# A change to a kernel

A Trainium2 kernel in raw Bass. Each change is traced through the code before it is run; then its result is given, and at the end why.

## The inputs

From the reference program:

~~~python
kernel_name = 'mk_gnn_resnorm_d4_gnn_r32_dc1c43'
~~~

The reference program's inputs, by name, type and shape:

~~~text
x: float32 [3125, 32]
src: int32 [53125]
dst: int32 [53125]
edge_attr_2: float32 [53125, 2]
L0_gnn_W_gat: float32 [32, 128]
L0_gnn_attn_l: float32 [4, 32]
L0_gnn_attn_r: float32 [4, 32]
L0_gnn_W_ih: float32 [96, 128]
L0_gnn_W_hh: float32 [96, 32]
L0_gnn_b_ih: float32 [96]
L0_gnn_b_hh: float32 [96]
L1_gnn_lambda_max: float32 [1]
L1_gnn_cheb_W: float32 [96, 32]
L1_gnn_cheb_b: float32 [32]
L1_gnn_src_W: float32 [32, 32]
L1_gnn_src_b: float32 [32]
L1_gnn_dst_W: float32 [32, 32]
L1_gnn_dst_b: float32 [32]
L1_gnn_attn: float32 [1, 32]
L2_gnn_weight: float32 [4, 4, 32, 32]
L3_gnn_beta: float32 [1]
~~~

## The kernel

This version passes the check below. Parts that the changes do not touch are left out, as marked.

~~~python
from contextlib import ExitStack
import concourse.bass as bass
from concourse import mybir
F32 = mybir.dt.float32
I32 = mybir.dt.int32
BF16 = mybir.dt.bfloat16
F16 = mybir.dt.float16
U16 = mybir.dt.uint16
ALU = mybir.AluOpType
ACT = mybir.ActivationFunctionType
X_AXIS = mybir.AxisListType.X
BIG = 1.0e30
# ... lines 13 to 16 left out
class Count:
    def __init__(self, n=0):
        self.n = n
        self.reg = None
        self.per = 0
    def up(self, k=1):
        self.n += k
        return self.at()
    def at(self, ahead=0):
        if self.reg is None:
            return self.n + ahead
        return self.reg * self.per + (self.n + ahead)
    def enter(self, reg, per):
        self.reg, self.per, self.first = reg, per, self.n
    def leave(self, turns):
        assert self.n - self.first == self.per, (self.n - self.first, self.per)
        self.n = self.first + self.per * turns
        self.reg = None
def gnn_kernel(nc, x, src, dst, edge_attr, W_gat, attn_l, attn_r, W_ih, W_hh, b_ih, b_hh,
# ... lines 36 to 38 left out
    H = attn_l.shape[0]
    P = 128
    NP = 125
    J = N // NP
    T = E // NP
    L = 25
    CH = T // L
    TURNS = (CH - 5) // 2
    HG = D + 1
    C0 = H * HG + H
    C1 = HG + 1
    W0 = D + 2 * H
    KV, KU = weight.shape[1], weight.shape[0]
    K2 = KU * KV
    CELLS = KU - 1
    CORNERS = 4
    YROW = CELLS * CELLS * CORNERS * D
    assert K2 * D == 512 and KU == KV == 4 and L == J and H * D == P
    assert N == NP * J and E == NP * T and T == CH * L and CH == 2 * TURNS + 5
# ... lines 58 to 62 left out
    SPLINE_ORDER = [("transpose", 0), ("product", 0), ("transpose", 1)] + \
        [step for g in range(2, last + 1) for step in (("transpose", g), ("product", g - 1))] + [("product", last)]
    MID = N // 2
    assert MID <= 2048
    BANK = 512
    LS = 5
    SLOTS = L // LS
# ... lines 70 to 75 stand in the diff
    PAD = 4
    ROUND = float(1 << 23)
    SLOT = 16
    with ExitStack() as ctx:
        def sb(name, shape, dt=F32):
            return ctx.enter_context(nc.sbuf_tensor(name, shape, dt))
        def sem(name):
            return ctx.enter_context(nc.semaphore(name))
# ... lines 84 to 93 left out
        starts4_dram = dram("starts4_dram", (P * T, H))
# ... lines 95 to 99 left out
        same = sb("same", [NP, T])
# ... lines 101 to 119 left out
        rows = sb("rows", [P, 2, L * W0])
        scan = sb("scan", [P, 2, L * C0])
        edges_d = sb("edges_d", [P, T * D])
# ... lines 123 to 146 left out
        first_row = sb("first_row", [P, W0])
# ... lines 148 to 153 left out
        lot_i = sb("lot_i", [P, LOTS], I32)
        lot_f = sb("lot_f", [NP, LOTS])
# ... lines 156 to 163 left out
        w_lr = sb("w_lr", [D, 2 * H])
# ... lines 165 to 176 left out
        ps = ctx.enter_context(nc.psum_tensor("ps", [P, 8, 512], F32))
# ... lines 178 to 186 left out
        vec_done = sem("vec_done")
# ... lines 188 to 195 left out
        cells_made = sem("cells_made")
        products_stored = [sem("products_stored0"), sem("products_stored1")]
        table_stored = sem("table_stored")
# ... lines 199 to 205 stand in the diff
        src_loaded = sem("src_loaded")
        rows_in = [sem("rows_in0"), sem("rows_in1")]
        srcT_made = sem("srcT_made")
# ... lines 209 to 213 left out
        last_hot_ready = sem("last_hot_ready")
        last_hot_begun = sem("last_hot_begun")
        rows_gathered = sem("rows_gathered")
# ... lines 217 to 235 left out
        def chunks(eng, counts, step, between=None):
            before = [c.n for c, per in counts]
            step(0, 0, 0)
            step(1, 1, L)
            if between:
                between()
            counts = [(c, c.n - n if per is None else per) for (c, per), n in zip(counts, before)]
            with eng.Fori(0, TURNS) as turn:
                for c, per in counts:
                    c.enter(turn, per)
                step(2, 0, turn * (2 * L) + 2 * L)
                step(3, 1, turn * (2 * L) + 3 * L)
            for c, per in counts:
                c.leave(TURNS)
            for k in range(CH - 3, CH):
                step(k, k % 2, k * L)
        PASSES = {
            "gat": (tab0_dram, W0, scan0_dram, C0, H),
            "cheb0": (tab_cheb_dram[0], D, scanD_dram, D, 0),
            "cheb1": (tab_cheb_dram[1], D, scanD_dram, D, 0),
            "gatv2": (tab_fsrc_dram, D, scan1_dram, C1, 1),
# ... lines 257 to 263 stand in the diff
            return nodes16[:, :].bitcast(BF16)[:, 0:3 * J * w].rearrange("p (i c) -> p i c", i=3)
        def flat2(t):
            return t[0:NP, :, :].rearrange("p a b -> p (a b)")
        def source_hots(name):
            if name == "gat":
                lots = [flat2(agg), flat2(aggn), flat2(work), flat2(work2)]
            elif name in ("cheb0", "cheb1"):
                lots = [edges_d[0:NP, :]]
            else:
                lots = [flat2(agg), flat2(aggn), smallT[0:NP, :], scan[0:NP, 0, L * C1:], scan[0:NP, 1, L * C1:]]
            n = PE_COLS[name] * NP + PAD
            cut = [a.bitcast(BF16)[:, i * n:(i + 1) * n] for a in lots for i in range(2 * a.shape[1] // n)]
# ... lines 276 to 281 stand in the diff
            return range(cut, n) if half else range(0, cut)
        def scan_views(name):
            C = max(PASSES[name][4], 0) * HG or D
            free = edges_d[0:NP, T * H:] if name == "gat" else bigT[0:NP, :]
            z = [free[:, b * C * L:(b + 1) * C * L].rearrange("p (c t) -> p c t", t=L) for b in range(2)]
            return z, free[:, 2 * C * L:3 * C * L].rearrange("p (c t) -> p c t", t=L), C
        staged = edges_d[:, 0:2 * LS * YROW].rearrange("p (b j c) -> p b j c", b=2, j=LS)
        slots = edges_d[:, 0:SLOTS * LS * CORNERS * D].rearrange("p (s c) -> p s c", s=SLOTS)
        at = 2 * LS * YROW
        basis = edges_d[0:NP, at:at + T * CORNERS].rearrange("p (t k) -> p t k", k=CORNERS)
# ... lines 292 to 297 left out
        def lay(t, at, count):
            return [t.bitcast(BF16)[0:NP, at + i * NA:at + i * NA + N] for i in range(count)]
        hots = [lay(scan[:, :, :].rearrange("p b c -> p (b c)"), 0, 4) + lay(bigT[:, :], 0, 1),
                lay(edges_d[:, :], 2 * SLOTS * LS * CORNERS * D, LS)]
        lot_hots = [h[:, 0:LS * LOTS * NP].rearrange("p (t l c) -> p t l c", t=LS, l=LOTS) for h in hots[0]]
        picked = [h[:, 0:LS * PICKS * 3 * D].rearrange("p (t k c) -> p t k c", t=LS, k=PICKS) for h in hots[1]]
        assert LS * PICKS * 3 * D <= N == LS * LOTS * NP and PICKS * 3 * D <= BANK
        assert 2 * SLOTS * LS * CORNERS * D + LS * NA <= 2 * at
        with nc.Block() as block:
            @block.sync
            def _(sp):
                vec_sync, scanned = Count(), Count()
                lambda_max_row = lambda_max.partition_broadcast(NP)
                sp.dma_start(dst_i[:, :], dst_grid).then_inc(graph_loaded, SLOT)
                sp.dma_start(src_f[:, :].bitcast(I32), src_grid).then_inc(weights_loaded, SLOT)
                sp.dma_start(X[:, :, :].rearrange("p j c -> p (j c)"), nodes(x)).then_inc(x_loaded, SLOT)
# ... lines 314 to 331 left out
                ]:
                    if a is lambda_max_row:
                        sp.wait_ge(tails_cleared, 1)
                        sp.dma_start(src_i[0:NP, :], src_grid).then_inc(src_loaded, SLOT)
                    sp.dma_start(t, a).then_inc(weights_loaded, SLOT)
                for u in range(KU):
                    sp.dma_start(w_spl[:, u * KV:(u + 1) * KV, :], weight[u].rearrange("v f o -> f v o"))\
                        .then_inc(weights_loaded, SLOT)
                sp.wait_ge(scan_cleared, 1)
                sp.dma_start(starts4_dram.rearrange("(p t) c -> p (t c)", t=T), scan[:, 0, 0:T * H])\
                    .then_inc(starts4_cleared, SLOT)
                def store_table(a, t):
                    sp.wait_ge(vec_for_sync, vec_sync.up())
                    sp.dma_start(nodes(a), t).then_inc(table_stored, SLOT)
                def load_edges(a, width, lots):
                    sp.wait_ge(scattered, lots * SLOT)
                    flat = a.rearrange("(p t) c -> p (t c)", t=T)
                    for i, (t0, t1) in enumerate(FILLS):
                        sp.dma_start(edges_d[:, t0 * width:t1 * width], flat[:, t0 * width:t1 * width])\
                            .then_inc(edges_in[i], SLOT)
                def clear_starts():
                    sp.wait_ge(dst_rows_in[J // LS - 1], LS * SLOT)
                    whole = scan[:, :, :].rearrange("p b c -> p (b c)")
                    flat = starts32_dram.rearrange("(p t) c -> p (t c)", t=T)
                    for a in range(0, T * D, 2 * L * C0):
                        sp.dma_start(flat[:, a:a + 2 * L * C0], whole).then_inc(starts32_cleared, SLOT)
                hots_n = Count()
                def run_pass(name, between=None):
# ... lines 360 to 385 stand in the diff
                    store(0, (CH - 1) * L)
                tabf = tab[:, :, :].rearrange("p j c -> p (j c)")
                scatf = scat[:, :, :].rearrange("p j c -> p (j c)")
                sp.wait_ge(srcT_ready, 1)
                TP = T // 5
                sp.dma_start(srcT_dram.rearrange("(i t) p -> t i p", t=TP),
                             src16[0:TP, 0, 0:5 * NP].rearrange("t (i p) -> t i p", i=5)).then_inc(srcT_stored, SLOT)
                store_table(tab0_dram, tabf[:, :])
                sp.wait_ge(srcT_stored, SLOT)
                run_pass("gat", lambda: load_edges(starts4_dram, H, J))
# ... lines 396 to 401 left out
                run_pass("gatv2", lambda: load_edges(starts32_dram, D, 2 * J + 3))
# ... lines 403 to 408 left out
                for g in range(J // LS):
                    sp.wait_ge(group_copied, tile_at[(g + 1) * LS - 1])
                    sp.dma_start(tab_y_dram.rearrange("(p j r) c -> p j (r c)", j=J, r=CELLS * CELLS)
# ... lines 412 to 415 left out
                run_pass("agnn", lambda: load_edges(starts32_dram, D, 3 * J + 4))
                for j in range(0, J, LS):
                    sp.wait_ge(vec_for_sync, vec_sync.up())
                    sp.dma_start(nodes(out)[:, j * D:(j + LS) * D], X[:, j:j + LS, :].rearrange("p j c -> p (j c)"))\
                        .then_inc(out_stored, SLOT)
                sp.wait_ge(out_stored, SLOT * (J // LS))
                for b in range(2):
                    sp.wait_ge(scan_stored[b], len(ORDER) * SLOT * ((CH + 1 - b) // 2))
                sp.wait_ge(table_stored, 7 * SLOT)
                sp.wait_ge(scattered, (3 * J + len(ORDER)) * SLOT)
            @block.gpsimd
            def _(pool):
                vec_pool, used = Count(), Count()
# ... lines 429 to 440 left out
                pool.iota(lot_i[:, :], [[1, LOTS]], base=0, channel_multiplier=LOTS).then_inc(consts_made, 1)
# ... lines 442 to 450 left out
                for i, (t, value) in enumerate((
# ... lines 452 to 466 left out
                def run_pass(name):
                    table, width, scan_dram, C, heads = PASSES[name]
                    n = ORDER.index(name)
# ... lines 470 to 476 stand in the diff
                    for b in range(2):
                        pool.wait_ge(scan_stored[b], stored[b].up(SLOT * ((CH + 1 - b) // 2)))
                    gather(local[:, 0:C], scan_dram, mend_get_i[:, 0:1], local_in)
                    pool.wait_ge(vec_for_pool, vec_pool.up())
                    scatter(scan_dram, mend_put_i[:, 0:1], mended[:, 0:C], E - 1)
                    pool.wait_ge(scattered, put.at())
# ... lines 483 to 485 left out
                for j in range(J):
                    gather(edges_d[:, j * T:(j + 1) * T].bitcast(I32), dst_grid, row_of[:, j:j + 1],
                           dst_rows_in[j // LS])
                pool.wait_ge(table_stored, tables.up(SLOT))
                gather(first_row[:, 0:W0], tab0_dram, first_i[:, 0:1], first_in)
                pool.wait_ge(vec_for_pool, vec_pool.up())
                pool.wait_ge(starts4_cleared, SLOT)
                scatter_starts(starts4_dram, H)
                pool.wait_ge(src_loaded, SLOT)
                run_pass("gat")
# ... lines 496 to 501 left out
                gather(first_row[:, 0:D], tab_fdst_dram, first_i[:, 0:1], first_in)
                run_pass("gatv2")
                pool.iota(nodes16[:, 0:LOTS * NP], [[1, LOTS], [LOTS, NP]], base=0, channel_multiplier=0,
# ... lines 505 to 508 left out
                for n in range(CH * SLOTS):
# ... lines 510 to 517 left out
                gather(first_row[:, 0:D], tab_xn_dram, first_i[:, 0:1], first_in)
                run_pass("agnn")
            @block.tensor
            def _(pe):
                operand, group, copied = Count(), Count(), Count()
                def in_groups(product, groups=GROUPS):
                    for tiles in groups:
# ... lines 525 to 527 left out
                        for a, j in enumerate(tiles):
                            ins = product(ps[:, n % 2, :], a, j)
# ... lines 530 to 533 left out
                def tile_T(t, j):
                    return t[:, j * NP:(j + 1) * NP]
                hots_n, halves = Count(), Count()
# ... lines 537 to 549 stand in the diff
                                        ins = pe.matmul(columns_ps[:, i, 0:PICKS * w],
                                                        hots_[b][lot][:, i * NP:i * NP + P],
                                                        parts_[:, part, at:at + PICKS * w],
# ... lines 553 to 558 stand in the diff
                    gather_rows(name)
                    if heads == 0:
                        pe.wait_ge(rows_turned, (ORDER.index(name) + 1) * CH)
                        pe.matmul(ps[0:NP, 6, 0:C], carry_qp[:, :], scan[0:NP, 0, (L - 1) * C:L * C],
# ... lines 563 to 565 left out
                    for h in range(heads):
                        ins = pe.matmul(ps[0:NP, 6, h * NP:(h + 1) * NP], ones[0:NP, 0:NP], diag[:, h, :],
# ... lines 568 to 570 left out
                    for h in range(heads):
                        ins = pe.transpose(ps[0:NP, 7, h * NP:(h + 1) * NP], cross[:, h * NP:(h + 1) * NP],
# ... lines 573 to 575 left out
                    for h in range(heads):
                        at = (L - 1) * C + h * HG
                        ins = pe.matmul(ps[0:NP, 6, h * HG:(h + 1) * HG], crossT[:, h, :],
                                        scan[0:NP, 0, at:at + HG], start=True, stop=True)
                    ins.then_inc(pe_for_vec, 1)
                def sum_into_sources():
                    picked_n = Count()
                    def turn_of(begin, end):
                        for c in range(SLOTS):
                            pe.wait_ge(slot_picked, picked_n.up())
                            for t in range(LS):
                                for lot in range(LOTS):
                                    ins = pe.matmul(ps[0:NP, lot, 0:PICKS * 3 * D], lot_hots[c][:, t, lot, :],
# ... lines 589 to 593 left out
                    with pe.Fori(0, CH - 2) as turn:
                        picked_n.enter(turn, SLOTS)
                        turn_of(False, False)
                    picked_n.leave(CH - 2)
# ... lines 598 to 600 left out
                pe.matmul(ps[0:NP, 4, 0:NP], ones[0:NP, 0:NP], diag[:, 0, :], start=True, stop=True)
                pe.matmul(ps[0:NP, 4, NP:2 * NP], ones[0:NP, 0:NP], diag[:, 1, :], start=True, stop=True)\
                    .then_inc(pe_for_vec, 1)
                pe.wait_ge(weights_loaded, SLOT * (18 + KU))
                pe.transpose(ps[:, 2, 0:3 * D], w_ih[:, :], ident[0:3 * D, 0:3 * D])
                pe.transpose(ps[:, 2, 3 * D:4 * D], w_gat[:, :], ident[0:D, 0:D])
                pe.transpose(ps[0:D, 3, 0:3 * D], w_hh[:, :], ident[0:3 * D, 0:3 * D]).then_inc(pe_for_vec, 1)
# ... lines 608 to 670 left out
                mend("agnn")
            @block.scalar
            def _(act):
                group, arg, value = Count(), Count(), Count()
                def copy_groups(place, source, func=ACT.Copy, groups=GROUPS):
                    for tiles in groups:
                        bank = ps[:, group.n % 2, :]
# ... lines 678 to 684 left out
                def columns(tiles):
                    return slice(tiles[0] * NP, (tiles[-1] + 1) * NP)
                scanned, stored = Count(), [Count(), Count()]
                gathered = [Count(), Count()]
                filled, taken, dve_hots, last_hots = Count(), Count(), Count(), Count()
                def last_hot(k, b, name):
                    if k >= CH:
                        return
                    hot = source_hots(name)[b][LOTS - 1]
                    act.wait_ge(source_hots_ready, dve_hots.up())
                    nc.scalar.activation(hot, src16[0:NP, b, 0:PE_COLS[name] * NP + PAD], ACT.Square,
                                         bias=last_lot_neg[:, 0:1]).then_inc(last_hot_begun, 1)
                    act.wait_ge(last_hot_begun, last_hots.up())
                    nc.scalar.activation(hot, hot, ACT.Relu, bias=1.0, scale=-1.0).then_inc(last_hot_ready, 1)
                def turn_rows(k, b, C, z):
                    act.wait_ge(chunk_scanned, scanned.up())
                    if stored[b].n or k >= 2:
                        act.wait_ge(scan_stored[b], stored[b].at())
                    stored[b].up(SLOT)
                    rows_ = scan[0:NP, b, 0:L * C].rearrange("p (t c) -> p t c", c=C)
                    n = z.shape[1]
                    return rows_[:, :, 0:n], z.rearrange("p c t -> p t c"), rows_[:, :, n:C]
# ... lines 707 to 716 stand in the diff
                        nc.scalar.activation(z[b][:, at:at + D, :], r[:, :, 0:D].rearrange("p t f -> p f t"),
                                             ACT.Copy).then_inc(rows_flipped, 1)
                        apply(ACT.Exp, rw[:, b, :, 0:heads, :])
                        act.wait_ge(act_for_vec, value.at())
                        nc.scalar.activation(
                            keep.rearrange("p (h g) t -> p h g t", g=HG)[:, :, :, 1:L],
                            rw[:, b, 0, 0:heads, 1:L].unsqueeze(2).broadcast_to([NP, heads, HG, L - 1]),
                            ACT.Copy).then_inc(keep_ready, 1)
                        last_hot(k + 2, b, name)
                        to, of, maxima = turn_rows(k, b, C, z[b])
# ... lines 727 to 734 stand in the diff
                    for k in range(2):
                        last_hot(k, k, name)
                    def step(k, b, t0):
                        act.wait_ge(rows_in[b], gathered[b].up(SLOT * (L - PE_COLS[name])))
                        act.wait_ge(rows_filled, filled.up())
                        taken.up(2)
                        nc.scalar.activation(z[b], rows[0:NP, b, 0:L * D].rearrange("p (t c) -> p c t", c=D),
                                             ACT.Copy).then_inc(rows_used, 1)
                        act.wait_ge(vec_for_act, arg.up())
                        nc.scalar.activation(keep[:, :, 1:L],
                                             samec[:, b, 1:L].unsqueeze(1).broadcast_to([NP, D, L - 1]),
                                             ACT.Copy).then_inc(act_for_vec, 1)
                        value.up()
                        last_hot(k + 2, b, name)
                        to, of, _ = turn_rows(k, b, D, z[b])
                        nc.scalar.activation(to, of, ACT.Copy).then_inc(rows_turned, 1)
                    chunks(act, [(arg, 2), (value, 2), (scanned, 2), (stored[0], SLOT), (stored[1], SLOT),
                                 (gathered[0], None), (gathered[1], None), (filled, 2), (taken, 4), (dve_hots, 2), (last_hots, 2)], step)
                def layer_norm():
                    apply(ACT.Sqrt, nodew[:, 7, :])
                copy_groups(lambda tiles: smallT[0:D, columns(tiles)], lambda bank, n: bank[0:D, 0:n * NP])
                apply(ACT.Sqrt, nodew[:, 4, :])
                act.wait_ge(starts32_cleared, SLOT * (T * D // (2 * L * C0)))
                softmax_pass("gat")
                for group_ in GROUPS:
                    copy_groups(lambda tiles: bigT[:, columns(tiles)], lambda bank, n: bank[:, 0:n * NP],
# ... lines 761 to 771 left out
                for group_ in GROUPS:
                    copy_groups(lambda tiles: bigT[0:3 * D, columns(tiles)], lambda bank, n: bank[0:3 * D, 0:n * NP],
                                groups=[group_])
                    copy_groups(lambda tiles: smallT[0:D, columns(tiles)], lambda bank, n: bank[0:D, 0:n * NP],
# ... lines 776 to 779 left out
                softmax_pass("gatv2")
                blocks_n = 0
                for what, g in SPLINE_ORDER:
# ... lines 783 to 790 left out
                    for j in tiles:
# ... lines 792 to 795 left out
                        to = staged[0:NP, lot % 2, j % LS, :].rearrange("p (v u a b c) -> p v u a b c", v=CELLS, u=CELLS,
# ... lines 797 to 810 left out
                with act.Fori(0, CH - 1) as turn:
                    slots_n.enter(turn, SLOTS)
                    high_parts()
                slots_n.leave(CH - 1)
                layer_norm()
                apply(ACT.Sqrt, nodew[:, 7, :])
                softmax_pass("agnn")
# ... lines 818 to 821 left out
            def _(vec):
                own = Count()
                pe_n, group_n, act_n = Count(), Count(), Count()
                gathered = [Count(), Count()]
                scanned = Count()
                edges_n, first_n, local_n, agg_n = Count(), Count(), Count(), Count()
# ... lines 828 to 834 left out
                halves = Count()
                src16_n = [Count(), Count()]
                making = {"lot": LOTS - 1}
                def start_hots(k, b, name):
                    making.update(lot=0 if k < CH else LOTS - 1, b=b, hots=source_hots(name)[b],
                                  n=PE_COLS[name] * NP + PAD)
                    if k < CH:
                        vec.wait_ge(src16_in[b], src16_n[b].up(SLOT))
                def more_hots(count=1):
                    for lot in range(making["lot"], min(making["lot"] + count, LOTS - 1)):
                        ins = vec.tensor_scalar(making["hots"][lot], src16[0:NP, making["b"], 0:making["n"]],
                                                lot_f[:, lot:lot + 1], None, ALU.is_equal)
                        if lot == LOTS - 2:
                            ins.then_inc(source_hots_ready, 1)
                        making["lot"] = lot + 1
                def make_picks(k, b, t0, name):
                    n = PE_COLS[name]
                    if k < CH:
# ... lines 853 to 864 stand in the diff
                            settle()
                        vec.memset(idle[:, half * 8 + pick:half * 8 + pick + 1], 0.0)
                        ins = vec.copy_predicated(to[:, cols[0]:cols[-1] + 1, 0:w],
                                                  over(picks[:, b, pick, cols[0]:cols[-1] + 1], w),
                                                  columns_ps[0:NP, cols[0]:cols[-1] + 1, pick * w:(pick + 1) * w])
                        if pick < PICKS - 1:
                            ins.then_inc(vec_done, 1)
                    ins.then_inc(half_taken, 1)
                def settle():
                    more_hots()
                    vec.wait_ge(vec_done, own.up())
# ... lines 876 to 878 left out
                vec.memset(rows[0:NP, :, :], 0.0)
                vec.memset(same[:, 0:1], 0.0).then_inc(vec_done, 1)
# ... lines 881 to 892 left out
                vec.tensor_tensor(same[:, 1:T], dst_i[:, 1:T], dst_i[:, 0:T - 1], ALU.is_equal)
                vec.wait_ge(pe_for_vec, pe_n.up())
                firsts, lasts = ps[0:NP, 4, 0:NP], ps[0:NP, 4, NP:2 * NP]
# ... lines 896 to 899 left out
                upto = edges_d[0:NP, 0:J * NP].rearrange("p (j q) -> p j q", j=J)
# ... lines 901 to 959 left out
                vec.tensor_copy(src16[0:TP, 0, 0:4 * NP], ps[0:TP, 6, 0:4 * NP])
                vec.tensor_copy(src16[0:TP, 0, 4 * NP:5 * NP], ps[0:TP, 7, 0:NP]).then_inc(srcT_ready, 1)
                vec.wait_ge(x_loaded, SLOT)
                vec.wait_ge(pe_for_vec, pe_n.up())
                lr = ps[0:NP, 3, 0:J * 2 * H].rearrange("p (j c) -> p j c", j=J)
                vec.tensor_copy(tab[0:NP, :, 0:D], X[:, :, :])
                vec.tensor_copy(scat[0:NP, :, 0:H], lr[:, :, H:2 * H])
# ... lines 967 to 977 left out
                for j in range(J):
                    if j % LS == 0:
                        vec.wait_ge(dst_rows_in[j // LS], LS * SLOT)
                    there = edges_d[0:NP, j * T:(j + 1) * T]
# ... lines 982 to 990 left out
                vec.tensor_copy(nodew[:, PREV, 0:1], ps[0:NP, 4, 2 * NP:2 * NP + 1]).then_inc(vec_done, 1)
# ... lines 992 to 1003 left out
                vec.tensor_copy(start_i[0:NP, :], per_node(TMP)).then_inc(vec_for_pool, 1)
                vec.wait_ge(act_for_vec, act_n.up())
# ... lines 1006 to 1025 stand in the diff
                    rest = rest.rearrange("p (j c) -> p j c", j=J)
                    high, mid, low = (table_parts(name)[:, i, :].rearrange("p (j c) -> p j c", j=J)
                                      for i in range(3))
# ... lines 1029 to 1033 left out
                    vec.tensor_copy(mid, rest).then_inc(vec_done, 1)
                    settle()
                    vec.tensor_tensor(rest, rest, mid, ALU.subtract).then_inc(vec_done, 1)
# ... lines 1037 to 1046 stand in the diff
                    vec.memset(z[1][:, :, L - 1:L], 0.0)
                    vec.memset(keep[:, :, 0:1], 0.0)
                    vec.memset(mrun[:, 1, :, L:L + 1], -BIG).then_inc(vec_done, 1)
                    settle()
                def scan_chunk(z, keep, b):
                    width = min(z[b].shape[1], HG)
                    for c in range(0, z[b].shape[1], width):
                        flat = z[b][:, c:c + width, :].rearrange("p c t -> p (c t)")
                        ins = vec.tensor_tensor_scan(flat, keep[:, c:c + width, :].rearrange("p c t -> p (c t)"), flat,
                                                     0.0, ALU.mult, ALU.add)
                    ins.then_inc(chunk_scanned, 1)
                    scanned.up()
                def softmax_pass(name, logits, fill_width, fill_at):
# ... lines 1060 to 1070 stand in the diff
                        make_picks(k + 1, 1 - b, t0 + L, name)
                        vec.wait_ge(half_taken, halves.at())
                        vec.tensor_scalar(brk[:, :], same[:, bass.ds(t0, L)], -1.0, BIG, ALU.add, ALU.mult)
                        logits(r, t0)
# ... lines 1075 to 1088 left out
                        more_hots(LOTS)
                        vec.wait_ge(act_for_vec, act_n.up())
                        w = rw[:, b, 1, 0:heads, :]
                        vec.wait_ge(rows_flipped, flipped.up())
# ... lines 1093 to 1099 left out
                        used.up()
                        if scanned.n:
                            vec.wait_ge(chunk_scanned, scanned.at())
# ... lines 1103 to 1106 left out
                                                           ALU.mult, ALU.add)
                        ins.then_inc(vec_done, 1)
                        settle()
# ... lines 1110 to 1117 stand in the diff
                    ins.then_inc(vec_for_pe, 1)
                    cr = cross[:, 0:heads * NP].rearrange("p (h q) -> p h q", h=heads)
                    ps6 = ps[0:NP, 6, 0:heads * NP].rearrange("p (h q) -> p h q", h=heads)
# ... lines 1121 to 1137 left out
                    vec.wait_ge(act_for_vec, act_n.up())
# ... lines 1139 to 1144 left out
                    vec.tensor_copy(crossT[:, 0:heads, :],
                                    ps[0:NP, 7, 0:heads * NP].rearrange("p (h q) -> p h q", h=heads))\
                        .then_inc(vec_for_pe, 1)
                    vec.wait_ge(pe_for_vec, pe_n.up())
                    vec.tensor_tensor(mended[0:NP, 0:heads * HG], mended[0:NP, 0:heads * HG],
                                      ps[0:NP, 6, 0:heads * HG], ALU.add).then_inc(vec_for_pool, 1)
                    agg_n.up(LS * SLOT)
                def block_in(m):
                    vec.wait_ge(agg_in[m], agg_n.at())
                def finish_sums():
                    vec.wait_ge(pe_for_vec, pe_n.up())
                    vec.wait_ge(local_in, local_n.up(SLOT))
                    vec.tensor_tensor(mended[0:NP, 0:D], local[0:NP, 0:D], ps[0:NP, 6, 0:D], ALU.add)\
                        .then_inc(vec_for_pool, 1)
                    agg_n.up(LS * SLOT)
                def sum_pass(name):
                    z, keep, n = scan_views(name)
                    start_scans(name)
                    vec.wait_ge(rows_used, used.at())
                    take_half(0, 0, 0, name)
                    def step(k, b, t0):
                        vec.tensor_scalar(samec[:, b, :], same[:, bass.ds(t0, L)], 1.0, None, ALU.mult)\
                            .then_inc(vec_for_act, 1)
                        gathered[b].up(SLOT * (L - PE_COLS[name]))
                        vec.wait_ge(rows_gathered, halves.at(1))
                        start_hots(k + 2, b, name)
                        take_half(k, b, 1, name)
                        vec.wait_ge(half_taken, halves.at())
                        vec.memset(idle[:, 15:16], 0.0).then_inc(rows_filled, 1)
                        used.up()
                        make_picks(k + 1, 1 - b, t0 + L, name)
                        more_hots(LOTS)
                        vec.wait_ge(act_for_vec, act_n.up())
                        vec.wait_ge(chunk_scanned, scanned.at())
                        vec.scalar_tensor_tensor(z[b][:, :, 0], z[1 - b][:, :, L - 1], samec[:, b, 0:1],
                                                 z[b][:, :, 0], ALU.mult, ALU.add).then_inc(vec_done, 1)
                        settle()
                        scan_chunk(z, keep, b)
                        vec.wait_ge(rows_used, used.at(-1))
                        take_half(k + 1, 1 - b, 0, name)
# ... lines 1185 to 1197 left out
                def layer_norm(ready=vec_done, js=ALL):
# ... lines 1199 to 1211 left out
                    vec.wait_ge(act_for_vec, act_n.up())
# ... lines 1213 to 1217 left out
                used, kept, flipped = Count(), Count(), Count()
# ... lines 1219 to 1221 left out
                def gat_logits(r, t0):
                    ed = edges_d[0:NP, bass.ds(t0 * H, L * H)].rearrange("p (t h) -> p h t", h=H)
# ... lines 1224 to 1236 left out
                vec.wait_ge(act_for_vec, act_n.up())
# ... lines 1238 to 1242 left out
                vec.wait_ge(act_for_vec, act_n.up())
# ... lines 1244 to 1250 left out
                vec.wait_ge(act_for_vec, act_n.up())
# ... lines 1252 to 1289 left out
                def gatv2_logits(r, t0):
                    ed = edges_d[0:NP, bass.ds(t0 * D, L * D)].rearrange("p (t c) -> p t c", c=D)
                    vec.tensor_tensor(prod[:, :, :], r, ed, ALU.add).then_inc(vec_done, 1)
# ... lines 1293 to 1340 left out
                for b in range(2):
                    vec.wait_ge(scan_stored[b], len(ORDER[:-1]) * SLOT * ((CH + 1 - b) // 2))
                slot_n = [Count() for c in range(SLOTS)]
                def spline_turn(t0, first):
                    if not first:
                        vec.wait_ge(slot_picked, summed.at())
# ... lines 1347 to 1352 left out
                    for c in range(SLOTS):
# ... lines 1354 to 1363 left out
                        if not first:
                            vec.wait_ge(slot_summed, summed.at(-SLOTS))
# ... lines 1366 to 1375 left out
                        vec.wait_ge(high_made, slots_n.at())
# ... lines 1377 to 1399 left out
                vec.wait_ge(slot_summed, CH * SLOTS)
# ... lines 1401 to 1414 left out
                vec.wait_ge(act_for_vec, act_n.up())
# ... lines 1416 to 1430 left out
                def agnn_logits(r, t0):
                    ed = edges_d[0:NP, bass.ds(t0 * D, L * D)].rearrange("p (t c) -> p t c", c=D)
                    vec.tensor_tensor(prod[:, :, :], r[:, :, 0:D], ed, ALU.mult).then_inc(vec_done, 1)
# ... lines 1434 to 1440 left out
                for m, js in enumerate(BLOCK_OF):
# ... lines 1442 to 1455 left out
                    vec.wait_ge(act_for_vec, act_n.up())
# ... lines 1457 to 1499 left out
~~~

## The check

Each version is built for the chip and then run in the instruction-level simulator with its race detector on. The run must end, and the outputs must be finite and agree with the reference within bounds. A version can fail by a data race, a semaphore race, a deadlock, NaN or inf, wrong values, a read of memory that it has not written, or a refusal by the build. The simulator fills memory that was never written with NaN and refuses most reads of bytes that still belong to an earlier tile. The race detector takes semaphore waits and drains, with what follows from them, as order. Queue order serves between TensorE's matmuls and transposes, except in the row-tile case below; on another engine it does not order a compute instruction's write after an earlier compute instruction's read, whatever the distance. It also counts as data races, when nothing orders them, two engines on one PSUM bank and 32-partition quadrant, reads included; two matmuls from different row tiles of one tiling mode into one bank and quadrant; and two Pool instructions in which different Q7 cores both read or both write the same 16 partitions, the cores being counted from each operand's start partition. A wait on an engine's compute instruction covers its earlier compute instructions. Most reads of SBUF or PSUM bytes last written under another tensor's name are refused, padding included.

## Change 1, to the kernel above

~~~diff
--- before.py
+++ after.py
@@ -70,6 +70,7 @@
     BLOCKS = J // LS
     PE_COLS = {"gat": 12, "cheb0": 14, "cheb1": 14, "gatv2": 14, "agnn": 14}
     PE_MOST = max(PE_COLS.values())
+    LEAD = {name: min(PE_COLS[name], L - PE_COLS[name]) for name in ("gat", "gatv2", "agnn")}
     LOTS = 5
     PICKS = 5
     assert J == LOTS * PICKS and all(n % 2 == 0 and n <= 16 for n in PE_COLS.values())
@@ -199,7 +200,7 @@
         dst_rows_in = [sem(f"dst_rows_in{i}") for i in range(5)]
         scattered = sem("scattered")
         first_in = sem("first_in")
-        edges_in = [sem("edges_in0"), sem("edges_in1")]
+        edges_in = [sem("edges_in0"), sem("edges_in1"), sem("edges_in2")]
         local_in = sem("local_in")
         agg_in = [sem(f"agg_in{m}") for m in range(J // LS)]
         block_ready = sem("block_ready")
@@ -257,7 +258,7 @@
             "agnn": (tab_x3_dram, HG, scan1_dram, C1, 1),
         }
         ORDER = list(PASSES)
-        FILLS = [(0, T // 2), (T // 2, T)]
+        FILLS = [(0, 3 * L), (3 * L, 9 * L), (9 * L, T)]
         GATHERED = {name: HG if name == "agnn" else D + H if name == "gat" else D for name in PASSES}
         def table_parts(name):
             w = GATHERED[name]
@@ -276,6 +277,12 @@
             assert len(cut) >= 2 * LOTS
             return [cut[0:LOTS], cut[LOTS:2 * LOTS]]
         columns_ps = ps[:, :, :].rearrange("p b c -> p (b c)").rearrange("p (i c) -> p i c", c=256)
+        def lead_columns(name, half):
+            n = LEAD[name]
+            cut = PE_COLS[name] // 4 * 2
+            return range(cut, n) if half else range(0, cut)
+        def row_gathers(name, k):
+            return range(LEAD[name] if k == 0 and name in LEAD else 0, L - PE_COLS[name])
         def half_columns(name, half):
             n = PE_COLS[name]
             cut = n // 4 * 2
@@ -360,26 +367,33 @@
                     table, width, scan_dram, C, heads = PASSES[name]
                     grid = scan_dram.rearrange("(p t) c -> p (t c)", t=T)
                     def load_sources(k, b, t0):
-                        if hots_n.n and k == 0:
+                        if k >= 2 or name in LEAD:
+                            if hots_n.n:
+                                sp.wait_ge(last_hot_ready, hots_n.at(-1))
+                        elif k == 0:
                             sp.wait_ge(last_hot_ready, hots_n.at())
-                        if k >= 2:
-                            sp.wait_ge(last_hot_ready, hots_n.at(-1))
                         hots_n.up()
                         n = PE_COLS[name]
                         sp.dma_start(src16[:, b, 0:n * NP], srcT_dram[bass.ds(t0 + L - n, n), :]
                                      .rearrange("t p -> (t p)").partition_broadcast(P)).then_inc(src16_in[b], SLOT)
+                    def load_lead():
+                        if hots_n.n:
+                            sp.wait_ge(last_hot_ready, hots_n.at())
+                        load_sources(0, 1, PE_COLS[name] - L)
                     def step(k, b, t0):
                         if k < CH - 1:
                             load_sources(k + 1, 1 - b, t0 + L)
-                        if name == "gat" and k == 0:
-                            clear_starts()
                         if k >= 2:
                             store(b, t0 - 2 * L)
                     def store(b, t0):
                         sp.wait_ge(rows_turned, scanned.up())
                         sp.dma_start(grid[:, bass.ds(t0 * C, L * C)], scan[:, b, 0:L * C])\
                             .then_inc(scan_stored[b], SLOT)
+                    if name in LEAD:
+                        load_lead()
                     load_sources(0, 0, 0)
+                    if name == "gat":
+                        clear_starts()
                     chunks(sp, [(scanned, 2), (hots_n, 2)], step,
                            between)
                     store(1, (CH - 2) * L)
@@ -470,7 +484,7 @@
                     for k in range(CH):
                         if k >= 2:
                             pool.wait_ge(rows_used, used.up())
-                        for t in range(L - PE_COLS[name]):
+                        for t in row_gathers(name, k):
                             gather(rows[:, k % 2, t * width:(t + 1) * width], table,
                                    src_i[:, k * L + t:k * L + t + 1], rows_in[k % 2])
                     used.up(2)
@@ -537,13 +551,13 @@
                 def gather_rows(name):
                     w = GATHERED[name]
                     hots_, parts_ = source_hots(name), table_parts(name)
-                    def step(k, b, t0):
+                    def step(k, b, t0, columns=half_columns):
                         pe.wait_ge(last_hot_ready, hots_n.up())
                         for half in range(2):
                             halves.up()
                             if halves.n > 2 or k >= 2:
                                 pe.wait_ge(half_taken, halves.at(-2))
-                            for i in half_columns(name, half):
+                            for i in columns(name, half):
                                 for lot in range(LOTS):
                                     for part in range(3):
                                         at = lot * PICKS * w
@@ -553,6 +567,8 @@
                                                         start=(lot == 0 and part == 0),
                                                         stop=(lot == LOTS - 1 and part == 2))
                             ins.then_inc(rows_gathered, 1)
+                    if name in LEAD:
+                        step(0, 1, 0, lead_columns)
                     chunks(pe, [(hots_n, 2), (halves, 4)], step)
                 def mend(name):
                     table, width, scan_dram, C, heads = PASSES[name]
@@ -707,10 +723,12 @@
                 def softmax_pass(name):
                     table, width, scan_dram, C, heads = PASSES[name]
                     z, keep, n = scan_views(name)
-                    for k in range(2):
-                        last_hot(k, k, name)
+                    for k, b in ((0, 1), (0, 0), (1, 1)):
+                        last_hot(k, b, name)
+                    taken.up(2)
                     def step(k, b, t0):
-                        act.wait_ge(rows_in[b], gathered[b].up(SLOT * (L - PE_COLS[name])))
+                        if row_gathers(name, k):
+                            act.wait_ge(rows_in[b], gathered[b].up(SLOT * len(row_gathers(name, k))))
                         act.wait_ge(half_taken, taken.up(2))
                         r = rows[0:NP, b, 0:L * width].rearrange("p (t w) -> p t w", w=width)
                         at = (heads - 1) * HG
@@ -727,8 +745,9 @@
                         nc.scalar.activation(maxima, mrun[:, b, 0:heads, 1:L + 1].rearrange("p h t -> p t h"),
                                              ACT.Copy)
                         nc.scalar.activation(to, of, ACT.Copy).then_inc(rows_turned, 1)
+                    per = SLOT * (L - PE_COLS[name])
                     chunks(act, [(arg, 2), (value, 2), (scanned, 2), (stored[0], SLOT), (stored[1], SLOT),
-                                 (gathered[0], None), (gathered[1], None), (taken, 4), (dve_hots, 2), (last_hots, 2)], step)
+                                 (gathered[0], per), (gathered[1], per), (taken, 4), (dve_hots, 2), (last_hots, 2)], step)
                     apply(ACT.Exp, cross[:, 0:heads * NP + heads])
                 def sum_pass(name):
                     z, keep, n = scan_views(name)
@@ -853,12 +872,14 @@
                         vec.tensor_scalar(picks[:, b, :, 0:n], pick_of[:, :, bass.ds(t0 + L - n, n)], 1.0, None,
                                           ALU.mult).then_inc(vec_done, 1)
                         settle()
-                def take_half(k, b, half, name):
+                def take_half(k, b, half, name, columns=half_columns, first=None, to_b=None):
                     if k >= CH:
                         return
                     width, w, n = PASSES[name][1], GATHERED[name], PE_COLS[name]
-                    cols = half_columns(name, half)
-                    to = rows[0:NP, b, (L - n) * width:L * width].rearrange("p (t c) -> p t c", c=width)
+                    cols = columns(name, half)
+                    first = L - n if first is None else first
+                    to = rows[0:NP, b if to_b is None else to_b, first * width:(first + n) * width]\
+                        .rearrange("p (t c) -> p t c", c=width)
                     vec.wait_ge(rows_gathered, halves.up())
                     for pick in range(PICKS):
                         if pick:
@@ -1006,20 +1027,35 @@
                 vec.reciprocal(per_node(DINV), per_node(DINV)).then_inc(vec_done, 1)
                 settle()
                 vec.tensor_tensor(per_node(DSOME), per_node(DINV), per_node(SOME), ALU.mult)
-                def fill_edges(width, at):
-                    ed = edges_d[0:NP, 0:T * width].rearrange("p (t c) -> p t c", c=width)
+                same_ps = ps[0:NP, 7, 0:T]
+                def edges_view(width):
+                    return edges_d[0:NP, 0:T * width].rearrange("p (t c) -> p t c", c=width)
+                def fill_edges(i, width, cs):
+                    ed, (t0, t1) = edges_view(width), FILLS[i]
+                    if cs[0] == 0:
+                        vec.wait_ge(edges_in[i], edges_n.at())
+                    for c in cs:
+                        ins = vec.tensor_tensor_scan(ed[:, t0:t1, c], same_ps[:, t0:t1], ed[:, t0:t1, c],
+                                                     ed[:, t0 - 1, c:c + 1] if i else 0.0, ALU.mult, ALU.add)
+                    ins.then_inc(vec_done, 1)
+                    settle()
+                def start_fill(width, at):
                     vec.wait_ge(first_in, first_n.up(SLOT))
                     edges_n.up(SLOT)
-                    for i, (t0, t1) in enumerate(FILLS):
-                        vec.wait_ge(edges_in[i], edges_n.at())
-                        if i == 0:
-                            vec.tensor_copy(ed[:, 0, :], first_row[0:NP, at:at + width]).then_inc(vec_done, 1)
-                            settle()
-                        for c in range(width):
-                            ins = vec.tensor_tensor_scan(ed[:, t0:t1, c], same[:, t0:t1], ed[:, t0:t1, c],
-                                                         ed[:, t0 - 1, c:c + 1] if i else 0.0, ALU.mult, ALU.add)
-                        ins.then_inc(vec_done, 1)
-                        settle()
+                    vec.wait_ge(edges_in[0], edges_n.at())
+                    vec.tensor_copy(edges_view(width)[:, 0, :], first_row[0:NP, at:at + width]).then_inc(vec_done, 1)
+                    settle()
+                    fill_edges(0, width, range(width))
+                    if width == H:
+                        for i in (1, 2):
+                            fill_edges(i, width, range(width))
+                def more_fill(k, width):
+                    if width == H:
+                        return
+                    for i, k0, k1 in ((1, 1, 3), (2, 4, 9)):
+                        if k0 <= k <= k1:
+                            n = k1 - k0 + 1
+                            fill_edges(i, width, range(width * (k - k0) // n, width * (k - k0 + 1) // n))
                 def begin_pass(name, table_, stores):
                     w = GATHERED[name]
                     rest = bigT[0:NP, 0:J * w] if name == "gat" else scan[0:NP, 1, 0:J * w]
@@ -1037,10 +1073,13 @@
                     settle()
                     vec.tensor_copy(low, rest).then_inc(vec_done, 1)
                     settle()
-                    for k in range(2):
-                        start_hots(k, k, name)
+                    for k, b in ((0, 1), (0, 0)) if name in LEAD else ((0, 0), (1, 1)):
+                        start_hots(k, b, name)
                         more_hots(LOTS)
-                    make_picks(0, 0, 0, name)
+                    if name in LEAD:
+                        make_picks(0, 1, PE_COLS[name] - L, name)
+                    else:
+                        make_picks(0, 0, 0, name)
                 HOT_COUNTS = [(halves, 4), (src16_n[0], SLOT), (src16_n[1], SLOT)]
                 def start_scans(name):
                     z, keep, n = scan_views(name)
@@ -1060,11 +1099,20 @@
                     table, width, scan_dram, C, heads = PASSES[name]
                     z, keep, n = scan_views(name)
                     start_scans(name)
+                    vec.tensor_copy(same_ps, same[:, :])
+                    take_half(0, 1, 0, name, lead_columns, 0, 0)
+                    vec.wait_ge(rows_gathered, halves.at(1))
+                    start_hots(1, 1, name)
+                    take_half(0, 1, 1, name, lead_columns, 0, 0)
+                    make_picks(0, 0, 0, name)
                     take_half(0, 0, 0, name)
-                    fill_edges(fill_width, fill_at)
+                    more_hots(LOTS)
+                    start_fill(fill_width, fill_at)
                     def step(k, b, t0):
                         r = rows[0:NP, b, 0:L * width].rearrange("p (t w) -> p t w", w=width)
-                        vec.wait_ge(rows_in[b], gathered[b].up(SLOT * (L - PE_COLS[name])))
+                        more_fill(k, fill_width)
+                        if row_gathers(name, k):
+                            vec.wait_ge(rows_in[b], gathered[b].up(SLOT * len(row_gathers(name, k))))
                         vec.wait_ge(rows_gathered, halves.at(1))
                         start_hots(k + 2, b, name)
                         take_half(k, b, 1, name)
@@ -1110,8 +1158,8 @@
                         vec.wait_ge(keep_ready, kept.up())
                         scan_chunk(z, keep, b)
                         take_half(k + 1, 1 - b, 0, name)
-                    chunks(vec, [(gathered[0], None), (gathered[1], None), (own, None), (act_n, 2),
-                                 (kept, 2), (used, 2), (flipped, 2), (scanned, 2)] + HOT_COUNTS, step)
+                    for k in range(CH):
+                        step(k, k % 2, k * L)
                     for h in range(heads):
                         ins = vec.tensor_scalar(diag[:, h, :], ident[0:NP, 0:NP], mrun[:, 0, h, L:L + 1], None,
                                                 ALU.mult)
~~~

### Trace

Step 1, the hunks in order.
- `LEAD`: gat min(12,13)=12; gatv2 and agnn min(14,11)=11.
- `edges_in2`, one more semaphore; `FILLS` becomes (0,75),(75,225),(225,T).
- `lead_columns`, `row_gathers`: index ranges.
- SP: `load_lead` into `src16[:, 1]`, new waits on `last_hot_ready`, `clear_starts` moved ahead of `chunks`.
- Pool: gathers of chunk 0 shortened.
- PE: one extra step with hot set 1.
- ACT: a third early `last_hot`, `taken.up(2)`, conditional `rows_in` wait, fixed `per`.
- `take_half`: `columns`, `first`, `to_b`.
- Vector fill: `same_ps` in bank 7, fills spread over chunks.
- `begin_pass`: hot order (0,1),(0,0), picks for the lead.
- Vector softmax: lead halves, then all CH steps unrolled.

Step 2, sizes. J=25, N=3125, D=32, H=4 and C0=136 are consistent with `H * D == P`, `K2 * D == 512`. `clear_starts` walks T*32 in pieces of 6800, so T is a multiple of 425 if pieces are whole. Bank 7 holds 512 fp32 and `src16[0:TP` needs T//5 within 128, so T=425, CH=17, TURNS=6. Then `same_ps` takes 425 of 512 words.

Step 3, SP's new waits. For gat `load_lead` starts with hots_n 0: no wait, source rows t0+L-n = 12-25+25-12 = 0, so rows 0..11. Then `load_sources(0, 0, 0)` has hots_n 1 and waits for 0, which holds at once. Step 0 loads chunk 1 into `src16[:, 1]` at hots_n 2, waiting for 1: the lead's last hot. Does that cover Vector's reads of the lead as well? ACT runs `last_hot` only after `act.wait_ge(source_hots_ready, dve_hots.up())`, which the Vector's fourth lot raises, so yes. Chunk 2 into buffer 0 waits for 2, chunk 0's last hot. Later passes begin with a wait on the whole total. Per lead pass SP counts 1+1+16 = 18.

Step 4, the other counts. ACT: three early calls plus k+2<17 for fifteen steps = 18. PE: lead plus 17 = 18. Vector's `start_hots`: lead, chunk 0, chunk 1, then chunks 2..16 = 18, the rest skipped by `k < CH`. They agree, and the order lead, 0, 1, 2 is the same on each engine.

Step 5, is there a cycle at the start of gat? ACT waits on `starts32_cleared` ahead of `softmax_pass("gat")`. SP's chunk 1 load now needs ACT's first last hot. Had `clear_starts` stayed after that load, the two would wait on each other; it now stands before `chunks`, and the two loads before it need only 0. The `dst_rows_in` wait is fed by Pool gathers that precede its run_pass. No cycle.

Step 6, the fill against SP. Vector's `start_fill` waits for `edges_in[0]`, issued by `between` after SP steps 0 and 1. Those need last hots 1 and 2, whose lots Vector made in `begin_pass`. Free of `start_fill`, hence reachable.

Step 7, hot set 1 reused. Does Vector overwrite set 1 while PE reads the lead? `vec.wait_ge(rows_gathered, halves.at(1))` asks for 2, both lead halves, before `start_hots(1, 1, name)`. ACT's fifth lot for chunk 1 follows `source_hots_ready` 3, later than that wait. The `more_hots(LOTS)` afterwards finishes all lots before step 0 resets `making`.

Step 8, PSUM of the gather. Lead halves are columns 0..5 (banks 0-2) and 6..10 or 6..11 (banks 3-5). PE's chunk 0 half 0 is halves 3 and waits `half_taken` 1; half 1 is 4 and waits 2. The even cut keeps halves in separate banks, so a Vector read of one half never meets a PE write of the other. Earlier readers of these banks on Vector and ACT precede `last_hot_ready` in their own streams, which PE waits on.

Step 9, coverage of chunk 0's rows. gat: lead 0..11, Pool column 12, PE columns 13..24. gatv2: lead 0..10, Pool none, PE 11..24. The `to` view with first=0 spans 14 columns and is cut to 11. Picks: `make_picks(0, 1, PE_COLS[name] - L, name)` starts at ds(0,n), matching the loaded rows. `table_parts` are settled before the lots that lead to PE. All columns are written.

Step 10, picks and rows hazards. Lead half 1's last `copy_predicated` raises `half_taken`, not `vec_done`. Step 0 rewrites `picks[:, 1]`; in between `make_picks(0, 0, 0, name)` raises `vec_done` and settles, covering it. ACT reads rows only at `half_taken` 4: taken 2 plus 2, equal to lead 2, chunk 0's 3 and 4. Rows set 0 from the previous pass: after cheb1's last read ACT raises `act_for_vec`, which Vector waited for in that step; after gatv2 the Exp before `mended` gives the same order.

Step 11, `gathered`. ACT's step 0 adds 16 (gat) or 0, and the loop steps add per = 16*13 or 16*11, so the assertion in `leave` holds. Under the old `None` it would have broken. Vector is unrolled and uses plain sums: set 0 gets 16, then 16+208, as Pool raises. An empty range skips the wait on both engines.

Step 12, `same_ps`. Columns use i up to 13, bank 6, so bank 7 is untouched by the gather; `mend` writes bank 7 only after Vector's `vec_for_pe`, past the last fill. gat's earlier read of bank 7 into `src16` raises `srcT_ready`, SP stores, and its loads are awaited by Vector. The copy into PSUM is fp32, a 4-byte write as the Trainium skill's PSUM page requires; that page allows one PSUM tensor input, and the scan's other input `ed` is in SBUF. The settles within `take_half` order the copy before the scans. Parts of the spline lines are left out.

Step 13, fill timing. Fill 1 takes columns 0-10, 10-21, 21-32 at k=1,2,3, ahead of logits; chunk 3 begins at 75. Fill 2 takes six shares at k=4..9; chunk 9 begins at 225. Each share's initial is t0-1 = 74 or 224, already filled and settled. The `edges_in` wait falls on the share with `cs[0] == 0`. gat fills everything up front.

Step 14, unrolled Vector. Steps receive real k and integer t0; `own`, `act_n`, `kept`, `used` grow plainly, and `sum_pass` continues from the totals. The left-out lines among 1075-1110 take the same arguments.

Step 15, weighing. No fault was met. The riskiest new access is hot set 1 and `src16[:, 1]` being used for the lead and then at once for chunk 1; it is closed by `vec.wait_ge(rows_gathered, halves.at(1))` and SP's wait at(-1). The remaining doubt is bank 7 in unseen lines. The forecast is a pass.

Verdict before the run: it passes the check (chance of passing: 84 in 100).

### Result

The version passed the check. It also gave the right result on a Trainium2 chip.

## Why change 1 passed

A near version deadlocked:

~~~text
DeadlockException: Deadlock detected!
simulate(): machine quiescent with 50 timeline(s) still parked — deadlock:
  core 0 I-14234: parked on SemWait { wait: SyncWait { sync_type: semaphore, id: 108, ant_name: Some("starts32_cleared"), wait_mode: sem_ge_imm, wait_value: Some(32), wait_reg: None }, receive_overhead_ns: 4 }
  core 0 I-15389: parked on SemWait { wait: SyncWait { sync_type: semaphore, id: 151, ant_name: Some("rows_gathered"), wait_mode: sem_ge_imm, wait_value: Some(1), wait_reg: None }, receive_overhead_ns: 7 }
[cut]
~~~

From that version to this one:

~~~diff
--- before.py
+++ after.py
@@ -384,6 +384,4 @@
                         if k < CH - 1:
                             load_sources(k + 1, 1 - b, t0 + L)
-                        if name == "gat" and k == 0:
-                            clear_starts()
                         if k >= 2:
                             store(b, t0 - 2 * L)
@@ -395,4 +393,6 @@
                         load_lead()
                     load_sources(0, 0, 0)
+                    if name == "gat":
+                        clear_starts()
                     chunks(sp, [(scanned, 2), (hots_n, 2)], step,
                            between)
~~~

The riskiest place is the start of gat on SP. The lead goes into `src16[:, 1]`, so the load of chunk 1 into the same buffer must wait for `last_hot_ready` to reach 1. ACT raises that only inside `softmax_pass("gat")`, which follows `act.wait_ge(starts32_cleared, SLOT * (T * D // (2 * L * C0)))`. With T = 425 that wait asks for 16 * 2 = 32, the value in the message.

In the near version `clear_starts()` came after `load_sources(k + 1, 1 - b, t0 + L)` on SP. SP therefore waited for ACT's last hot, while ACT waited for the clearing that SP had not issued. The instruction parked on `rows_gathered` at 1 is likely Vector's first lead `take_half`: PE cannot begin the lead without that same hot. The other parked timelines are cut from the message.

Here `clear_starts()` stands before `chunks`. Only the lead and chunk 0 loads precede it, and in gat they need 0. Its own wait on `dst_rows_in` is fed by Pool gathers issued before Pool's pass. The deciding rule, from the code and the message, is that a queue blocked on a wait issues nothing behind it. The kernel before the change kept the late clearing safely, because chunk 1's load did not wait in gat. The chip run was also right.

The trace in hindsight. The forecast was right. Step 5 decided it: it named the very cycle the near version ran into, and the call that breaks it. The recount gives T = 425, CH = 17, 18 hots on each engine, and the clearing in two pieces, which agrees with the 32 in the message. Step 10's ordering after gatv2, step 12's use of bank 7 and step 14's unprinted body rested partly on left-out lines; the pass settles that the checker met no fault there. Step 8's earlier bank readers were argued only in general, and the pass covers them too.

To carry over. When a prefetch gains a buffer-reuse wait, list what its queue issues behind that wait, and check whether the engine that must satisfy the wait is itself held by one of those later instructions.
